# A change to a kernel

A Trainium2 kernel in raw Bass. Each change is traced through the code before it is run; then its result is given, and at the end why.

## The inputs

From the reference program:

~~~python
kernel_name = 'mk_seq_postln_d1_jaxref_r4_2a0948'
_drawn_inputs = setup_inputs
def setup_inputs(seed: int=0):
    np.random.seed(seed)
    _w = jnp.asarray
    def _L0_attn_setup():
        import jax, jax.numpy as jnp
        import numpy as np
        N_EMBD = 256
        N_HEAD = 16
        HEAD_DIM = N_EMBD // N_HEAD
        ROPE_BASE = 10000.0
        def _apply_rotary(x, cos, sin):
            x1, x2 = (x[..., 0::2], x[..., 1::2])
            return jnp.concatenate([x1 * cos - x2 * sin, x1 * sin + x2 * cos], axis=-1)
        key = jax.random.key(seed)
        k1, k2, k3, k4 = jax.random.split(key, 4)
        B, T, C = (4, 256, N_EMBD)
        x = jax.random.normal(k1, (B, T, C), dtype=jnp.float32)
        Wqkv = jax.random.normal(k2, (C, 3 * C), dtype=jnp.float32) * (1.0 / np.sqrt(C))
        Wproj = jax.random.normal(k3, (C, C), dtype=jnp.float32) * (1.0 / np.sqrt(C))
        cascade_w = jnp.ones((N_HEAD - 1,), dtype=jnp.float32) * 0.1
        return {'x': x, 'Wqkv': Wqkv, 'Wproj': Wproj, 'cascade_w': cascade_w}
    _L0_attn_in = _L0_attn_setup()
    def _L0_ffn_setup():
        import jax, jax.numpy as jnp
        import numpy as np
        B, S, H, I, E = (2, 1024, 256, 128, 8)
        key = jax.random.key(seed)
        ks = jax.random.split(key, 5)
        scale_h = 1.0 / np.sqrt(H)
        scale_i = 1.0 / np.sqrt(I)
        return {'hidden_states': jax.random.normal(ks[0], (B, S, H), dtype=jnp.float32), 'gate_w': jax.random.normal(ks[1], (E, H), dtype=jnp.float32) * scale_h, 'w_gate': jax.random.normal(ks[2], (E, I, H), dtype=jnp.float32) * scale_h, 'w_up': jax.random.normal(ks[3], (E, I, H), dtype=jnp.float32) * scale_h, 'w_down': jax.random.normal(ks[4], (E, H, I), dtype=jnp.float32) * scale_i}
    _L0_ffn_in = _L0_ffn_setup()
    _d = {'L0_attn_x': _L0_attn_in['x'], 'L0_attn_Wqkv': _L0_attn_in['Wqkv'], 'L0_attn_Wproj': _L0_attn_in['Wproj'], 'L0_attn_cascade_w': _L0_attn_in['cascade_w'], 'L0_ffn_gate_w': _L0_ffn_in['gate_w'], 'L0_ffn_w_gate': _L0_ffn_in['w_gate'], 'L0_ffn_w_up': _L0_ffn_in['w_up'], 'L0_ffn_w_down': _L0_ffn_in['w_down']}
    _x0 = _d['L0_attn_x']
    _d['L0_attn_x'] = jax.random.normal(jax.random.fold_in(jax.random.key(seed), 1), (16, 1024, 256), dtype=_x0.dtype)
    del _x0
    return _d
def setup_inputs(seed=0):
    import zlib
    import numpy as np
    out = dict(_drawn_inputs(seed))
    spreads = {'L0_attn_cascade_w': (0.10000000149011612, 0.2)}
    factors = {}
    for name, (base, spread) in spreads.items():
        noise = np.random.default_rng([zlib.crc32(name.encode()), seed]).standard_normal(out[name].shape)
        drawn = base * np.exp(spread * noise) if base else spread * noise
        out[name] = jnp.asarray(drawn.astype(out[name].dtype))
    for name, factor in factors.items():
        out[name] = (out[name] * factor).astype(out[name].dtype)
    return out
~~~

## The kernel

This version passes the check below. Parts that the changes do not touch are left out, as marked.

~~~python
import numpy as np
import concourse.bass as bass
from concourse import mybir
F32 = mybir.dt.float32
BF16 = mybir.dt.bfloat16
I32 = mybir.dt.int32
ALU = mybir.AluOpType
EXP = mybir.ActivationFunctionType.Exp
TANH = mybir.ActivationFunctionType.Tanh
COPY = mybir.ActivationFunctionType.Copy
IDENTITY = mybir.ActivationFunctionType.Identity
AX = mybir.AxisListType
P = 128
# ... lines 14 to 18 left out
    def wait_ge(self, sem, value):
        if value > self.passed.get(id(sem), 0):
            self.passed[id(sem)] = value
            self.e.wait_ge(sem, value)
class Stage:
    def __init__(self, kind, key, hold=0, frees=False, after=()):
        self.kind, self.key, self.hold, self.frees, self.after = kind, key, hold, frees, tuple(after)
        self.bank, self.before, self.era = None, None, None
def block_kernel(nc, x, xt, wqkv, wproj, wproj_t, cascade, gate, experts, ident_d, identb_d, mask_d, window_d, prefix_d,
                 cos_d, sin_d, tile_no_d, expert_no_d, row_no_d, block_no_d, iota_d, zeros_d, out):
    from contextlib import ExitStack
    B, T, C = xt.shape[0], xt.shape[2], xt.shape[1]
    NH = 16
    HD = C // NH
    STACK_LOADS = 6
    TB = T // P
    KT = C // P
    HPT = P // HD
    SLOTS = 4
    GROUPS = B // SLOTS
    UNITS = B * NH
    BLOCKS = UNITS * TB
    SPAN = HPT * SLOTS
# ... lines 42 to 52 left out
    E = experts.shape[0] // P
    I = P
    WROW = experts.shape[1]
    GTOK = SLOTS * T
    GBLK = GTOK // P
    TILES = GBLK + E - 1
    NTOK = B * T
    ROW = C + 1
    EPS = 1e-5
    LN2 = 0.6931471805599453
    WB = 512
    STRIP = 32
# ... lines 65 to 68 left out
    NET = 4
# ... lines 70 to 106 left out
    RUN = {g: 4 if g < GROUPS - 1 else 8 for g in range(GROUPS)}
# ... lines 108 to 134 left out
        was = [k for k in range(i) if LOADS[k][0] == LOADS[i][0]]
# ... lines 136 to 152 left out
    def value_job(n):
        m = n // 2
        r, slot = divmod(m, SLOTS)
        room = (("pv", ((r - 1) * SPAN - SLOTS + slot, TB - 1)),) if r >= 2 else ()
# ... lines 157 to 166 left out
        job, quads = [], list(quads)
# ... lines 168 to 196 left out
    ROUTE_OPS = 14
    HOT = 4
    def route_job(g):
        all_hot = tuple(("f_hot", g * QUADS + q) for q in range(QUADS))
        job = [Stage("r_count", g, hold=1.2, after=all_hot), Stage("r_copy", g, frees=True)]
        job += [Stage("r_op", (g, k)) for k in range(ROUTE_OPS)]
        job += [Stage("r_tile", (g, k)) for k in range(3)]
        for m in range(GBLK // HOT):
            job += [Stage("r_hot", (g, m), after=(("r_sum", (g, m - 2)),) if m >= 2 else ()),
                    Stage("r_sum", (g, m), hold=0 if m else 9.0)]
        job += [Stage("r_take", g, frees=True), Stage("r_ids", g)]
        return job
    def tile_job(g, r):
        tiles = list(range(r, TILES, RUN[g]))
        ahead = list(range(r, TILES, RUN[g - 1])) if g and r < RUN[g - 1] else []
        stored = tuple(("f_store", g * QUADS + q) for q in range(QUADS))
        job = [Stage("t_gather", (g, tiles[0]),
                     after=stored + (("r_ids", g),) + tuple(("t_stat", (g - 1, j)) for j in ahead[-1:]))]
        for m, j in enumerate(tiles):
            n = (g, j)
            if m or g < GROUPS - 1:
                job.append(Stage("t_weights", n))
            if m + 1 < len(tiles):
                job.append(Stage("t_gather", (g, tiles[m + 1])))
            if m >= BATCH:
                out_before = (("t_out", (g, out_ahead(g, j))),)
            else:
                out_before = tuple(("t_out", (g - 1, k)) for k in ahead[-BATCH:])
            job += [Stage("t_scale", n, after=(("t_gather", n),)), Stage("t_turn", n, hold=1.2), Stage("t_turned", n, frees=True),
                    Stage("t_gu", n, hold=2.4, after=(("t_weights", n),)), Stage("t_tanh", n), Stage("t_gate", n),
                    Stage("t_up", n, frees=True),
                    Stage("t_down", n, hold=1.2), Stage("t_add", n, frees=True, after=out_before), Stage("t_stat", n)]
        return job
    def norm_batches(g):
        if g == GROUPS - 1:
            return [tuple(range(j, min(j + LAST_BATCH, TILES))) for j in range(0, TILES, LAST_BATCH)]
        return [tuple(tiles[m:m + BATCH]) for tiles in (list(range(r, TILES, RUN[g])) for r in range(RUN[g]))
                for m in range(0, len(tiles), BATCH)]
    def out_ahead(g, j):
        return j - RUN[g] * BATCH
    def norm_job(g, of):
        b = (g, of)
        return ([Stage("t_aggr", b, after=tuple(("t_stat", (g, j)) for j in of)),
# ... lines 240 to 267 left out
        f_weigh=("DVE", 0.12), r_count=("PE", 0.23), r_copy=("DVE", 0.55), r_op=("DVE", 0.25), r_tile=("DVE", 1.4),
# ... lines 269 to 273 left out
    MOVES = dict(
        tables=("SP", 2, 1 << 20), x_load=("SP", 1, 1 << 20), constants=("SP", 14, 1 << 20), qk_send=("SP", 1, 393216), f_load=("SP", 2, 1 << 19),
        f_early=("SP", 2, 786432), f_x=("SP", 1, 1 << 19), f_store=("SP", 1, 526336), t_weights=("SP", 4, 393216),
        stack=("SP", 1, 65536), hout=("SP", 1, 65536), last_out=("SP", 4, 65536), rows_out=("SP", 3.4, 16384),
# ... lines 278 to 280 left out
    def timetable():
# ... lines 282 to 450 left out
        done = {}
        bank_until = {b: 0.0 for b in range(POOL_BANKS)}
        bank_of, side_held = {}, set()
        over = [False]
# ... lines 455 to 527 left out
        def heads(engine, more=0):
# ... lines 529 to 543 left out
        def fits(engine, t, busy):
            after = lateness(engine, t + busy)
# ... lines 546 to 548 left out
        def begin(job, rank):
            active.append(job)
            since[id(job)] = max(engine_free["ACT"], 0.0)
            job_rank[id(job)] = rank
            kept.append(job)
            return job
# ... lines 555 to 603 left out
        def choose(engine, anyhow):
            free = engine_free[engine]
            crit = None
            for n, o in heads(engine):
                t = known(*o)
                if t is None:
                    continue
                if o[0] in ("rows", "fill_a"):
                    b = min(bank_until.values())
                    if b == float("inf"):
                        continue
                    t = max(t, b)
                t = max(t, free)
                rank = (0, due(*o)) if t <= free + 1e-9 else (1, t)
                if crit is None or rank < crit[0]:
                    crit = (rank, t, n, o)
            best = None
            for job in active:
                s = job[0]
                if side_engine(s) != engine:
                    continue
                t = side_known(s, job)
                if t is None:
                    continue
                b = None
                if s.hold:
                    b, t = bank_for(s, t)
                    if b is None:
                        continue
                t = max(t, free)
                if crit is not None and (t > crit[1] or (t == crit[1] and engine in ("PE", "DVE", "POOL"))):
                    continue
                rank = (0 if t <= free + 1e-9 else 1, t if t > free + 1e-9 else 0, first_rank(s) if of_first(s) else -2 if holds(s) else job_rank[id(job)])
                if best is not None and rank >= best[0]:
                    continue
                if engine != "ACT" and not anyhow and not of_first(s) and t - since[id(job)] < (HOLDING if holds(s) else OVERDUE) and not fits(engine, t, side_time(s)):
                    continue
# ... lines 641 to 709 left out
        def turn(x_):
# ... lines 711 to 744 left out
            if x_ > 3 and (x_ - 2) % (NH * SLOTS) == 0:
                g = (x_ - 3) // (NH * SLOTS)
                if g < GROUPS - 1:
                    waiting["finish", g] = [begin(finish_job(g, range(f, QUADS, 2)), 1) for f in range(2)]
            if 0 <= UNITS - 2 - x_ < EARLY:
                begin([Stage("f_early", (GROUPS - 1) * QUADS + EARLY - 1 - (UNITS - 2 - x_),
                             after=(last_out(GROUPS - 1, NH // 2 - 1), last_out(GROUPS - 1, NH // 2 - 2)))], 1)
# ... lines 752 to 760 left out
        def onward():
            for g in range(GROUPS - 1):
                if ("finish", g) in waiting and not any(waiting["finish", g]) and not any(waiting.get(("tiles", g - 1), [])):
                    del waiting["finish", g]
                    waiting["route", g] = [begin(route_job(g), 1)]
                if ("route", g) in waiting and not any(waiting["route", g]):
                    del waiting["route", g]
                    waiting["tiles", g] = [begin(job, 2 + g) for job in tile_jobs(g)]
        def after_attention():
            over[0] = True
            g = GROUPS - 1
            ended = max(engine_free["ACT"], engine_free["DVE"])
            for b in range(POOL_BANKS, 7):
                bank_until[b] = ended
                used_by[b] = ("attention", 0)
            begin(route_job(g), 0)
            for r_ in range(RUN[g]):
                ahead = list(range(r_, TILES, RUN[g - 1])) if r_ < RUN[g - 1] else []
                begin([Stage("t_weights", (g, r_), after=(("r_op", (g, ROUTE_OPS - 1)),) + tuple(
                    ("t_stat", (g - 1, j)) for j in ahead[-1:]))], 1)
            for job in tile_jobs(g):
                begin(job, 2 + g)
        turn(0)
        next_turn = 1
        while True:
            guessed.clear()
            due_by.clear()
            if at["ACT", 0] == len(main) and not over[0]:
                turn(UNITS + 2)
                after_attention()
            options = []
            for anyhow in (False, True):
                for n, engine in enumerate(ENGINES):
                    c = choose(engine, anyhow)
                    if c is not None:
                        options.append((c[0], n, engine, c))
# ... lines 797 to 814 left out
        for kind, key in placed:
# ... lines 816 to 818 left out
    orders, nth, total = timetable()
# ... lines 820 to 822 left out
    TILE_OF = {(g, j): (j % RUN[g], j // RUN[g]) for g in range(GROUPS) for j in range(TILES)}
    ctx = ExitStack()
    with ctx:
# ... lines 826 to 843 left out
        w_qkv = sb("w_qkv", [P, KT, 3 * C])
# ... lines 845 to 860 left out
        A_RING, B_RING = ring_places(A_LONG, NEG), ring_places(B_LONG, NET)
        att_a = sb("att_a", [P, A_RING[NEG]])
        NORM_COLS = 6 + 2 + 3 + 1
        RUNNER_COLS = 2 * ROW + 2 * C + 2 * P + WROW + BATCH * (C + NORM_COLS)
# ... lines 865 to 869 left out
        q_stack = sb("q_stack", [P, 2, SLOTS, T], BF16)
        k_stack = sb("k_stack", [P, 2, SLOTS, T], BF16)
        att_t = sb("att_t", [P, B_RING[NET]])
# ... lines 873 to 894 left out
        class Columns:
            def __init__(self, name, width, ap=None):
                self.ap, self.at = (sb(name, [P, width])[:, :] if ap is None else ap), 0
            def take(self, *shape):
                n = 1
                for d in shape:
                    n *= d
                ap = self.ap[:, self.at:self.at + n]
                self.at += n
                return ap if len(shape) == 1 else ap.rearrange("p (a b) -> p a b", b=shape[1])
        FINISHER_COLS = KT * WB + 4 * ROW + 4 * NORM_COLS + 4 * (2 * E + 2)
        class Norm:
            def __init__(self, cols, n):
                self.stats, self.moments, self.newton = cols.take(n, 6), cols.take(n, 2), cols.take(3, n)
                self.rstd = cols.take(n)
        class Finisher:
            def __init__(self, name, ap=None):
                cols = Columns(f"finisher_{name}", FINISHER_COLS, ap)
                self.ho = cols.take(KT, WB)
                self.x2 = cols.take(4, ROW)
                self.norm = Norm(cols, 4)
                self.logit, self.cand = cols.take(4, E), cols.take(4, E)
                self.top, self.top_e = cols.take(4), cols.take(4)
                self.in_sig, self.x_sig, self.out_sig = (signal(f"s_{k}_{name}") for k in ("in", "x", "out"))
        class Runner:
            def __init__(self, name, ap=None):
                cols = Columns(f"runner_{name}", RUNNER_COLS, ap)
                self.xs = [cols.take(ROW) for _ in range(2)]
                self.xw, self.xwT = cols.take(C), cols.take(C)
                self.half, self.hiddenT = cols.take(P), cols.take(P)
                w = self.w_all = cols.take(WROW)
                self.w_gu = w[:, 0:KT * 2 * I].rearrange("p (k g i) -> p k g i", k=KT, g=2)
                self.w_down = w[:, KT * 2 * I:WROW]
                self.y = cols.take(BATCH, C)
                self.norm = Norm(cols, BATCH)
                self.w_sig = signal(f"s_w_{name}")
                self.xs_sig = [signal(f"s_xs{i}_{name}") for i in range(2)]
                self.out_sig = [signal(f"s_out{i}_{name}") for i in range(BATCH)]
        v_cols = v_sb[:, :, :, :].rearrange("p a b c -> p (a b c)")
        finishers = [Finisher(f"f{i}") for i in range(2)]
        finishers += [Finisher(f"p{i}", of_proj[:, i * FINISHER_COLS:(i + 1) * FINISHER_COLS]) for i in range(EARLY - 2)]
        finishers += [Finisher(name, stack[:, :, :, :].rearrange("p a b c -> p (a b c)").bitcast(F32))
                      for name, stack in (("q", q_stack), ("k", k_stack))]
        last_cols = Columns("last_norms", TILES * NORM_COLS, of_proj[:, (EARLY - 2) * FINISHER_COLS:FOR_PROJ])
        assert (EARLY - 2) * FINISHER_COLS + TILES * NORM_COLS <= FOR_PROJ
        last_norms = {of: Norm(last_cols, len(of)) for of in norm_batches(GROUPS - 1)}
        def norm_of(b):
            g, of = b
            return last_norms[of] if g == GROUPS - 1 else runner_of((g, of[0])).norm
        runners = [Runner(f"r{i}", runner_cols[i]) for i in range(4)]
        runners += [Runner(f"v{i}", v_cols[:, i * RUNNER_COLS:(i + 1) * RUNNER_COLS]) for i in range(3)]
        runners.append(Runner("a", att_a[:, 0:RUNNER_COLS]))
        FIN_OF, fin_jobs = {}, {f: [] for f in range(QUADS)}
        for g in range(GROUPS):
            for q in range(QUADS):
                f = finisher_no(g, q)
                fin_jobs[f].append(g * QUADS + q)
                FIN_OF[g * QUADS + q] = (f, len(fin_jobs[f]))
        run_jobs = {r: [] for r in range(8)}
        for g in range(GROUPS):
            for j in range(TILES):
                run_jobs[j % RUN[g]].append((g, j))
        RUN_NO = {n: k for r in run_jobs for k, n in enumerate(run_jobs[r])}
        XS, xs_used = {}, {}
        gathers = {}
        for r in run_jobs:
            for n in run_jobs[r]:
                b = TILE_OF[n][1] % 2
                xs_used.setdefault((r, b), []).append(n)
                gathers[n] = len(xs_used[r, b])
                XS[n] = (b, xs_used[r, b][-2] if gathers[n] > 1 else None)
        BATCH_OF = {(g, j): (g, of) for g in range(GROUPS) for of in norm_batches(g) for j in of}
        def runner_of(n):
            return runners[TILE_OF[n][0]]
        def y_of(n):
            return runner_of(n).y[:, TILE_OF[n][1] % BATCH, :]
        def outs(r, q, until):
            return len([n for n in run_jobs[r] if TILE_OF[n][1] % BATCH == q and n < until])
        def earlier(n):
            r, k = TILE_OF[n][0], RUN_NO[n]
            return run_jobs[r][k - 1] if k else None
        onehot = sb("onehot", [P, GBLK, E], BF16)
        count = sb("count", [P, 2, GBLK * E])
        upto = sb("upto", [P, GBLK, E])
# ... lines 979 to 1002 left out
        s_a_filled, s_b_filled = signal("s_a_filled"), signal("s_b_filled")
        s_max = signal("s_max")
        s_exp_a, s_exp_b = signal("s_exp_a"), signal("s_exp_b")
        s_pv = signal("s_pv")
# ... lines 1007 to 1030 left out
        DONE_PV = BLOCKS
        def wait_bank(pe, before):
# ... lines 1033 to 1039 left out
            elif kind == "attention":
                pe.wait_ge(s_exp_b, BLOCKS)
# ... lines 1042 to 1049 left out
        def tensor_program(engine):
# ... lines 1051 to 1065 left out
            def fill_b(u, p):
# ... lines 1067 to 1077 left out
                engine.matmul(scores[:, base:base + P], mask[:, :], identb[:, :], start=False, stop=True,
                              skip_group_check=True).then_inc(s_b_filled, 1)
            def att_v(u, p):
# ... lines 1081 to 1090 left out
                for c in range(P // STRIP):
                    made = engine.matmul(pv[32 * c:32 * c + 32, 0:2 * P].rearrange("p (n r) -> p n r", r=STRIP)[:, j:TB, :], lhsT,
                                         w[:, 0:TB - j, c * STRIP:(c + 1) * STRIP], start=(j == 0), stop=(p == TB - 1),
                                         skip_group_check=True)
                made.then_inc(s_pv, 1)
            for stage in orders["PE"]:
                    kind, n = stage.kind, stage.key
                    room = bank_ap(stage.bank) if stage.bank is not None else None
# ... lines 1099 to 1106 left out
                    elif kind == "rows":
# ... lines 1108 to 1111 left out
                        engine.transpose(room[0:TURNED, 0:P // 2].bitcast(BF16), bits[:, :], identb[:, :]).then_inc(s_rows, 1)
                    elif kind in ("qk_a", "qk_b"):
# ... lines 1114 to 1122 left out
                        made = engine.matmul(room, w_qkv[:, k, col:col + P], xT[x_room(load)[0]][:, k, c % 2 * WB:(c % 2 + 1) * WB],
                                             start=(k == 0), stop=(k == KT - 1))
                        if k == KT - 1:
                            made.then_inc(s["qk_b"], 1)
                    elif kind in ("v_a", "v_b"):
# ... lines 1128 to 1134 left out
                        for j in (0, 1) if kind == "v_a" else (2, 3):
                            for k in range(KT):
                                t0 = (4 * quad + j) * P
                                made = engine.matmul(room[:, j * P:(j + 1) * P], xT[x_room(load)[0]][:, k, t0:t0 + P],
                                                     w_qkv[:, k, col:col + P], start=(k == 0), stop=(k == KT - 1))
                        if kind == "v_b":
                            made.then_inc(s["v_b"], 1)
                    elif kind in ("f_pa", "f_pb"):
# ... lines 1143 to 1147 left out
                        for k in range(KT):
                            tile = 2 * two + j
                            made = engine.matmul(room[:, j * C:(j + 1) * C], f.ho[:, k, tile * P:(tile + 1) * P],
                                                 w_proj[:, k, :], start=(k == 0), stop=(k == KT - 1))
                        if j == 1:
                            made.then_inc(s["f_pb"], 1)
                    elif kind == "w_mean":
# ... lines 1155 to 1157 left out
                        for k in range(KT):
                            made = engine.matmul(room[:, 0:STRIP], mean_of, w_gate[:, k, :], start=(k == 0), stop=(k == KT - 1))
                        made.then_inc(s["w_mean"], 1)
                    elif kind == "w_fold":
                        pe.wait_ge(s["w_center"], 1)
                        wait_bank(pe, stage.before)
                        for half in range(KT):
                            for k in range(KT):
                                made = engine.matmul(room[:, half * STRIP:(half + 1) * STRIP], w_proj_t[:, k, half * P:(half + 1) * P],
                                                     w_gate[:, k, :], start=(k == 0), stop=(k == KT - 1))
                        made.then_inc(s["w_fold"], 1)
                    elif kind == "g_x":
# ... lines 1170 to 1173 left out
                        for j in range(4):
                            for k in range(KT):
                                tokens = xT[x_room(load)[0]][:, k, :].rearrange("p (q n t) -> p q n t", q=2, n=4)[:, :, j, :]
                                made = engine.matmul(room[j * STRIP:(j + 1) * STRIP, 0:2 * P].rearrange("p (q t) -> p q t", q=2),
                                                     w_gate[:, k, :], tokens, start=(k == 0), stop=(k == KT - 1),
                                                     skip_group_check=True)
                        made.then_inc(s["g_x"], 1)
                    elif kind == "f_gate":
# ... lines 1182 to 1185 left out
                        for j in range(4):
                            for k in range(KT):
                                tokens = f.ho[:, k, :].rearrange("p (c n r) -> p c n r", c=4, n=4)[:, :, j, :]
                                made = engine.matmul(room[j * STRIP:(j + 1) * STRIP, 0:P].rearrange("p (c r) -> p c r", c=4),
                                                     w_fold[:, k, :], tokens, start=(k == 0), stop=(k == KT - 1),
                                                     skip_group_check=True)
                        made.then_inc(s["f_gate"], 1)
                    elif kind == "r_count":
                        pe.wait_ge(s["f_hot"], QUADS * (n + 1))
                        wait_bank(pe, stage.before)
                        for k in range(2):
                            made = engine.matmul(room[:, k * GBLK * E:(k + 1) * GBLK * E], prefix[:, k * P:(k + 1) * P],
                                                 onehot[:, :, :].rearrange("p n e -> p (n e)"), start=True, stop=True)
                        made.then_inc(s["r_count"], 1)
                    elif kind == "r_sum":
# ... lines 1201 to 1204 left out
                        for k in range(HOT):
                            b = m * HOT + k
                            made = engine.matmul(room[:, 0:2 * TILES], row_hot[:, m % 2, k, :],
                                                 tile_hot[:, b, :, :].rearrange("p a t -> p (a t)"),
                                                 start=(b == 0), stop=(b == GBLK - 1))
                        made.then_inc(s["r_sum"], 1)
                    elif kind == "t_turn":
                        r = runner_of(n)
                        pe.wait_ge(s["t_scale"], nth["t_scale", n])
                        wait_bank(pe, stage.before)
                        for k in range(KT):
                            made = engine.transpose(room[:, k * P:(k + 1) * P], r.xw[:, k * P:(k + 1) * P], ident[:, :])
                        made.then_inc(s["t_turn"], 1)
                    elif kind == "t_gu":
                        r = runner_of(n)
                        pe.wait_ge(s["t_turned"], nth["t_turned", n])
                        pe.wait_ge(r.w_sig, 16 * (RUN_NO[n] + 1))
                        wait_bank(pe, stage.before)
                        for two in range(2):
                            for k in range(KT):
                                made = engine.matmul(room[:, two * P:(two + 1) * P], r.w_gu[:, k, two, :],
                                                     r.xwT[:, k * P:(k + 1) * P], start=(k == 0), stop=(k == KT - 1))
                        made.then_inc(s["t_gu"], 1)
                    elif kind == "t_down":
                        r = runner_of(n)
                        pe.wait_ge(s["t_up"], nth["t_up", n])
                        wait_bank(pe, stage.before)
                        engine.matmul(room[:, 0:C], r.hiddenT, r.w_down, start=True, stop=True).then_inc(s["t_down"], 1)
        def load_x(line, engine, n):
            r, slot = divmod(LOADS[n][1], SLOTS)
            k, was = x_room(n)[0], x_before(n)
            if was is not None:
                _, m, whats, _ = LOADS[was]
                if whats != "qk":
                    line.wait_ge(s["v_b"], nth["v_b", 2 * m + 1])
                if whats != "v":
                    line.wait_ge(s["qk_b"], nth["qk_b", 4 * m + 3])
                    if with_gate(m):
                        line.wait_ge(s["g_x"], nth["g_x", m])
            engine.dma_start(xT[k], xt[r // KT * SLOTS + slot].rearrange("(k p) t -> p k t", p=P)).then_inc(s_xt[k], 16)
        def scalar_program(engine):
# ... lines 1246 to 1252 left out
            def exp_b(u, p):
# ... lines 1254 to 1257 left out
                act.wait_ge(s_pv, k - NET + 1)
                act.wait_ge(s_b_filled, k + 1)
                engine.activation(att_t[:, ring:ring + end - base], scores[:, base:end], EXP,
                                  accum_out=col_sum[:, n, j:j + 1]).then_inc(s_exp_b, 1)
            for stage in orders["ACT"]:
                    kind, n = stage.kind, stage.key
                    room = bank_ap(stage.bank) if stage.bank is not None else None
# ... lines 1265 to 1282 left out
                    elif kind == "v_move":
                        m, quad = n // 2, n % 2
                        r, slot = m // SLOTS, m % SLOTS
                        act.wait_ge(s["v_b"], nth["v_b", n])
                        if r >= 2:
                            act.wait_ge(s_pv, ((r - 1) * SPAN - SLOTS + slot + 1) * TB)
                        engine.copy(v_sb[:, r % 2, slot, quad * WB:(quad + 1) * WB], room).then_inc(s["v_move"], 1)
# ... lines 1290 to 1300 left out
                    elif kind == "t_norm":
# ... lines 1302 to 1304 left out
                        for k, j in enumerate(n[1]):
                            y_ = y_of((n[0], j))
                            made = engine.activation(y_, y_, IDENTITY, bias=norm.newton[:, 0, k:k + 1], scale=norm.rstd[:, k:k + 1])
                        made.then_inc(s["t_norm"], 1)
                    elif kind == "t_turned":
# ... lines 1310 to 1314 left out
                        engine.copy(runner_of(n).xwT, room[:, 0:C]).then_inc(s["t_turned"], 1)
                    elif kind == "t_scale":
# ... lines 1317 to 1321 left out
                        engine.activation(r.xw, r.xs[b][:, 0:C], COPY, scale=r.xs[b][:, C:ROW]).then_inc(s["t_scale"], 1)
                    elif kind == "t_tanh":
# ... lines 1324 to 1327 left out
                        engine.activation(r.half, room[:, 0:P], TANH, scale=0.5).then_inc(s["t_tanh"], 1)
        def vector_program(engine):
            dve = Line(engine)
            own = [0]
            def chained(made):
                made.then_inc(s_dve, 1)
# ... lines 1334 to 1339 left out
            def newton_step(norm, sem, shift):
# ... lines 1341 to 1345 left out
                made = engine.scalar_tensor_tensor(out=norm.rstd, in0=a_, scalar=1.5, in1=y_, op0=ALU.add, op1=ALU.mult)
                if shift:
                    dve.wait_ge(s_dve, chained(made))
                    made = engine.scalar_tensor_tensor(out=a_, in0=norm.moments[:, :, 0], scalar=-1.0, in1=norm.rstd, op0=ALU.mult,
                                                       op1=ALU.mult)
                made.then_inc(sem, 1)
            engine.memset(bits[:, :], 0.0).then_inc(s_set_up, 1)
            engine.memset(mean_of, 1.0 / C).then_inc(s_set_up, 1)
# ... lines 1354 to 1383 left out
            for stage in orders["DVE"]:
                    kind, n = stage.kind, stage.key
                    room = bank_ap(stage.bank) if stage.bank is not None else None
# ... lines 1387 to 1393 left out
                    elif kind == "o_move":
                        _, h, slot = coords(n)
                        dve.wait_ge(s_pv, (n + 1) * TB)
                        dve.wait_ge(s_hout[h % 2], 64 * (head(n) // 2))
                        engine.tensor_copy(o_sb[:, h % 2, slot, :], pv[:, 0:2 * P]).then_inc(s_oev, 1)
                    elif kind == "qk_turn":
                        cols = slice(n % 2 * WB, (n % 2 + 1) * WB)
                        dve.wait_ge(s["qk_b"], nth["qk_b", n])
# ... lines 1402 to 1407 left out
                        engine.stream_shuffle(crossed, room, SWAP).then_inc(s["qk_turn"], 1)
# ... lines 1409 to 1424 left out
                    elif kind == "f_add":
                        q, two = n
# ... lines 1427 to 1430 left out
                        engine.tensor_tensor(y_, room.rearrange("p (n c) -> p n c", n=2), y_, ALU.add).then_inc(s["f_add"], 1)
                    elif kind == "f_stat":
                        q, two = n
# ... lines 1434 to 1462 left out
                    elif kind == "w_folded":
                        dve.wait_ge(s["w_fold"], 1)
                        engine.tensor_copy(w_fold[:, :, :].rearrange("p k e -> p (k e)"), room[:, 0:KT * STRIP]).then_inc(
                            s["w_folded"], 1)
                    elif kind == "g_turn":
# ... lines 1468 to 1470 left out
                        engine.transpose(g_room[:, :], room[:, 0:2 * P]).then_inc(s["g_turn"], 1)
# ... lines 1472 to 1478 left out
                    elif kind == "f_across":
# ... lines 1480 to 1482 left out
                        engine.transpose(f.ho[:, 0, 0:P], room[:, 0:P]).then_inc(s["f_across"], 1)
# ... lines 1484 to 1645 left out
                        engine.tensor_tensor(out_id[:, n % 2, :], of_token[:, 0, :], number[:, 0, :], ALU.add).then_inc(s["r_ids"], 1)
# ... lines 1647 to 1670 left out
                    elif kind == "t_add":
                        r, b, (g, j) = runner_of(n), XS[n][0], n
                        dve.wait_ge(s["t_down"], nth["t_down", n])
                        if RUN_NO[n] >= BATCH:
                            dve.wait_ge(r.out_sig[TILE_OF[n][1] % BATCH], 16 * outs(TILE_OF[n][0], TILE_OF[n][1] % BATCH, n))
                        engine.tensor_tensor(y_of(n), room[:, 0:C], r.xs[b][:, 0:C], ALU.add).then_inc(s["t_add"], 1)
# ... lines 1677 to 1680 left out
                    elif kind == "t_norm":
                        norm = norm_of(n)
                        dve.wait_ge(s["t_newton"], nth["t_newton", n])
                        for k, j in enumerate(n[1]):
                            y_ = y_of((n[0], j))
                            made = engine.tensor_scalar(y_, y_, norm.moments[:, k, 0:1], norm.rstd[:, k:k + 1],
                                                        ALU.subtract, ALU.mult)
                        made.then_inc(s["t_norm"], 1)
        def pool_program(engine):
            pool = Line(engine)
            own = [0]
            def small(made):
                made.then_inc(s_small, 1)
# ... lines 1694 to 1751 left out
            for stage in orders["POOL"]:
# ... lines 1753 to 1761 left out
                    elif kind == "qk_cross" or kind == "qk_sin" and stage.era == 0:
                        cols = slice(n % 2 * WB, (n % 2 + 1) * WB)
# ... lines 1764 to 1793 left out
                    elif kind == "t_gather":
                        g, j = n
                        r, (b, was) = runner_of(n), XS[n]
                        pool.wait_ge(s["r_ids"], g + 1)
                        if TILE_OF[n][0] == 7:
                            pool.wait_ge(s_exp_a, BLOCKS)
                        if n == (0, 0):
                            last = max(m for room, m, whats, _ in LOADS if room == 1)
                            pool.wait_ge(s["v_b"], nth["v_b", 2 * last + 1])
# ... lines 1803 to 1805 left out
                        if TILE_OF[n][0] >= 4:
                            pool.wait_ge(s_pv, DONE_PV)
                        if was:
                            pool.wait_ge(s["t_add"], nth["t_add", was])
                        engine.indirect_dma_start(
                            out=r.xs[b][:, :], out_offset=None, in_=x2_rows[g],
                            in_offset=bass.IndirectOffsetOnAxis(ap=in_id[:, g % 2, j:j + 1], axis=0)).then_inc(r.xs_sig[b], 16)
                    elif kind == "t_out":
                        r, j = runner_of(n), n[1]
                        pool.wait_ge(s["t_norm"], nth["t_norm", BATCH_OF[n]])
                        engine.indirect_dma_start(
# ... lines 1817 to 1819 left out
                            oob_is_err=False).then_inc(r.out_sig[TILE_OF[n][1] % BATCH], 16)
        def sync_program(engine):
            sp = Line(engine)
            def load(dst, src):
                engine.dma_start(dst, src).then_inc(s_loaded, 16)
            engine.dma_start(w_qkv[:, :, :], wqkv.rearrange("(k p) n -> p k n", p=P)).then_inc(s_w_qkv, 16)
# ... lines 1826 to 1851 left out
            def load_stack(hh, slot, n):
                group, h = divmod(hh, NH)
                r, par = group * KT + h // HPT, h % 2
                if hh >= 2:
                    sp.wait_ge(s_b_filled, blocks_done((hh - 2) * SLOTS + slot, TB - 1))
                sp.wait_ge(s_set_up, READY)
                for b in range(NPARTS):
                    sp.wait_ge(s_parts[b], 16 * len(range(b, 4 * (r * SLOTS + slot + 1), NPARTS)))
# ... lines 1860 to 1863 left out
            def load_zeros(par, slot):
                engine.dma_start(k_stack[ROWS_QK:ROWS_A, par, slot, :], zeros_d).then_inc(s_stack[par][slot], 16)
            def load_rows(n):
# ... lines 1867 to 1870 left out
                sp.wait_ge(f.out_sig, 16 * (job - 1))
                engine.dma_start(f.x2[:, :, 0:C], x[g * SLOTS + slot, quad]).then_inc(f.x_sig, 16)
            for stage in orders["SP"]:
# ... lines 1874 to 1878 left out
                    elif kind == "hout":
                        u, c = n
                        group, h, _ = coords(u)
                        sp.wait_ge(s_oev, u + 1)
                        engine.dma_start(head_out[group, c, h], o_sb[32 * c:32 * c + HD, h % 2, :, :]).then_inc(s_hout[h % 2], 16)
                    elif kind == "last_out":
                        group, h, slot = coords(n)
                        sp.wait_ge(s_oev, n + 1)
# ... lines 1887 to 1889 left out
                    elif kind == "rows_out":
                        half_rows = NPART * TB
                        u, w = n - 1, n - 3
                        sp.wait_ge(s_rows_out, n)
# ... lines 1894 to 1901 left out
                    elif kind == "tables":
                        half = n % KT
                        if n:
                            sp.wait_ge(s["qk_sin"], 16 * n)
# ... lines 1906 to 1909 left out
                    elif kind == "qk_send":
# ... lines 1911 to 1914 left out
                        sp.wait_ge(s["qk_third"], nth["qk_third", n])
# ... lines 1916 to 1918 left out
                    elif kind in ("f_early", "f_load"):
# ... lines 1920 to 1928 left out
                        for k in range(2):
                            sp.wait_ge(s_hout[k], 64 * (heads - (k if kind == "f_load" and g == GROUPS - 1 else 0)))
                        if kind == "f_load" and g == GROUPS - 1:
                            sp.wait_ge(s_last[slot], 64)
                        if job > 1:
                            sp.wait_ge(s["f_logit"], nth["f_logit", fin_jobs[fi][job - 2]])
                        if 2 <= fi < EARLY:
                            for k in range(NPARTS):
                                sp.wait_ge(s_parts[k], 16 * len(range(k, 16 * ROUNDS, NPARTS)))
                            sp.wait_ge(s["v_b"], total["v_b"])
                        elif fi >= EARLY:
                            sp.wait_ge(s_b_filled, BLOCKS)
                        for k in now:
                            engine.dma_start(
                                f.ho[:, k, :].rearrange("p (c t) -> p c t", t=P),
                                head_out[g, :, k * HPT:(k + 1) * HPT, :, slot, half].rearrange(
                                    "c h d t -> (h d) c t")).then_inc(f.in_sig, 16)
                        if kind == "f_early":
                            load_rows(n)
                    elif kind == "f_x":
                        load_rows(n)
                    elif kind == "t_weights":
                        g, j = n
                        r, was = runner_of(n), earlier(n)
                        sp.wait_ge(s["r_weights"], g + 1)
                        if TILE_OF[n][0] >= 4:
                            sp.wait_ge(s_pv, DONE_PV)
                        if TILE_OF[n][0] == 7:
                            sp.wait_ge(s_exp_a, BLOCKS)
                        if was:
                            sp.wait_ge(s["t_down"], nth["t_down", was])
                        first = engine.value_load(weight_id[0:1, g % 2, j:j + 1], min_val=0, max_val=(E - 1) * P)
                        engine.dma_start(r.w_all, experts[bass.ds(first, P), :]).then_inc(r.w_sig, 16)
                    elif kind == "f_store":
                        f = finishers[FIN_OF[n][0]]
                        g, q = divmod(n, QUADS)
                        sp.wait_ge(s["f_weigh"], nth["f_weigh", n])
                        sp.wait_ge(s["f_norm"], nth["f_norm", (n, 3)])
                        engine.dma_start(x2_rows[g][q * WB:(q + 1) * WB, :].rearrange("(n p) c -> p n c", p=P),
                                         f.x2[:, :, :]).then_inc(f.out_sig, 16)
            for k in range(2):
                sp.wait_ge(s_hout[k], 64 * ((NH // 2) * GROUPS - k))
            for k in range(NPARTS):
                sp.wait_ge(s_parts[k], 16 * len(range(k, 16 * ROUNDS, NPARTS)))
            for slot in range(SLOTS):
                sp.wait_ge(s_last[slot], 64)
            for k, f in enumerate(finishers):
                sp.wait_ge(f.out_sig, 16 * len(fin_jobs[k]))
            for k, r in enumerate(runners):
                for q in range(BATCH):
                    sp.wait_ge(r.out_sig[q], 16 * outs(k, q, (GROUPS, 0)))
# ... lines 1980 to 1998 left out
def lay_out(x, wqkv, wproj, cascade, gate, w_gate, w_up, w_down):
    x, wqkv, wproj, cascade, gate, w_gate, w_up, w_down = (
        np.ascontiguousarray(a) for a in (x, wqkv, wproj, cascade, gate, w_gate, w_up, w_down))
    B, T, C = x.shape
    E, I, _ = w_gate.shape
    NH, SLOTS = cascade.shape[0] + 1, 4
    HD = C // NH
    GBLK = SLOTS * T // P
    TILES = GBLK + E - 1
# ... lines 2008 to 2017 left out
    arrays = dict(
# ... lines 2019 to 2022 left out
        experts=np.ascontiguousarray(np.concatenate([
# ... lines 2024 to 2038 left out
~~~

## The check

Each version is built for the chip and then run in the instruction-level simulator with its race detector on. The run must end, and the outputs must be finite and agree with the reference within bounds. A version can fail by a data race, a semaphore race, a deadlock, NaN or inf, wrong values, a read of memory that it has not written, or a refusal by the build. The simulator fills memory that was never written with NaN and refuses most reads of bytes that still belong to an earlier tile.

## Change 1, to the kernel above

~~~diff
--- before.py
+++ after.py
@@ -214,8 +214,10 @@
                      after=stored + (("r_ids", g),) + tuple(("t_stat", (g - 1, j)) for j in ahead[-1:]))]
         for m, j in enumerate(tiles):
             n = (g, j)
-            if m or g < GROUPS - 1:
+            if g < GROUPS - 1:
                 job.append(Stage("t_weights", n))
+            elif m and m + 1 < len(tiles):
+                job.append(Stage("t_weights", (g, tiles[m + 1])))
             if m + 1 < len(tiles):
                 job.append(Stage("t_gather", (g, tiles[m + 1])))
             if m >= BATCH:
@@ -778,6 +780,8 @@
                 ahead = list(range(r_, TILES, RUN[g - 1])) if r_ < RUN[g - 1] else []
                 begin([Stage("t_weights", (g, r_), after=(("r_op", (g, ROUTE_OPS - 1)),) + tuple(
                     ("t_stat", (g - 1, j)) for j in ahead[-1:]))], 1)
+            for r_ in range(RUN[g]):
+                begin([Stage("t_weights", (g, RUN[g] + r_), after=(("r_op", (g, ROUTE_OPS - 1)),))], 1.5)
             for job in tile_jobs(g):
                 begin(job, 2 + g)
         turn(0)
@@ -922,9 +926,7 @@
                 self.xs = [cols.take(ROW) for _ in range(2)]
                 self.xw, self.xwT = cols.take(C), cols.take(C)
                 self.half, self.hiddenT = cols.take(P), cols.take(P)
-                w = self.w_all = cols.take(WROW)
-                self.w_gu = w[:, 0:KT * 2 * I].rearrange("p (k g i) -> p k g i", k=KT, g=2)
-                self.w_down = w[:, KT * 2 * I:WROW]
+                self.w_room = [cols.take(WROW)]
                 self.y = cols.take(BATCH, C)
                 self.norm = Norm(cols, BATCH)
                 self.w_sig = signal(f"s_w_{name}")
@@ -944,6 +946,13 @@
         runners = [Runner(f"r{i}", runner_cols[i]) for i in range(4)]
         runners += [Runner(f"v{i}", v_cols[:, i * RUNNER_COLS:(i + 1) * RUNNER_COLS]) for i in range(3)]
         runners.append(Runner("a", att_a[:, 0:RUNNER_COLS]))
+        def halves(cols, first):
+            return [cols[:, first + k * WROW:first + (k + 1) * WROW] for k in range(2)]
+        q_cols, k_cols = (stack[:, :, :, :].rearrange("p a b c -> p (a b c)").bitcast(F32) for stack in (q_stack, k_stack))
+        second_room = halves(w_qkv[:, :, :].rearrange("p k n -> p (k n)"), 0) + halves(q_cols, FINISHER_COLS) + halves(
+            k_cols, FINISHER_COLS) + halves(att_t, 0)
+        for r, room in zip(runners, second_room):
+            r.w_room.append(room)
         FIN_OF, fin_jobs = {}, {f: [] for f in range(QUADS)}
         for g in range(GROUPS):
             for q in range(QUADS):
@@ -955,6 +964,12 @@
             for j in range(TILES):
                 run_jobs[j % RUN[g]].append((g, j))
         RUN_NO = {n: k for r in run_jobs for k, n in enumerate(run_jobs[r])}
+        W_BUF, W_BEFORE = {}, {}
+        for r in run_jobs:
+            for n in run_jobs[r]:
+                b = TILE_OF[n][1] % 2 if n[0] == GROUPS - 1 else 0
+                same = [k for k in run_jobs[r] if k < n and W_BUF[k] == b]
+                W_BUF[n], W_BEFORE[n] = b, same[-1] if same else None
         XS, xs_used = {}, {}
         gathers = {}
         for r in run_jobs:
@@ -966,6 +981,10 @@
         BATCH_OF = {(g, j): (g, of) for g in range(GROUPS) for of in norm_batches(g) for j in of}
         def runner_of(n):
             return runners[TILE_OF[n][0]]
+        def w_gu(n):
+            return runner_of(n).w_room[W_BUF[n]][:, 0:KT * 2 * I].rearrange("p (k g i) -> p k g i", k=KT, g=2)
+        def w_down(n):
+            return runner_of(n).w_room[W_BUF[n]][:, KT * 2 * I:WROW]
         def y_of(n):
             return runner_of(n).y[:, TILE_OF[n][1] % BATCH, :]
         def outs(r, q, until):
@@ -1222,14 +1241,14 @@
                         wait_bank(pe, stage.before)
                         for two in range(2):
                             for k in range(KT):
-                                made = engine.matmul(room[:, two * P:(two + 1) * P], r.w_gu[:, k, two, :],
+                                made = engine.matmul(room[:, two * P:(two + 1) * P], w_gu(n)[:, k, two, :],
                                                      r.xwT[:, k * P:(k + 1) * P], start=(k == 0), stop=(k == KT - 1))
                         made.then_inc(s["t_gu"], 1)
                     elif kind == "t_down":
                         r = runner_of(n)
                         pe.wait_ge(s["t_up"], nth["t_up", n])
                         wait_bank(pe, stage.before)
-                        engine.matmul(room[:, 0:C], r.hiddenT, r.w_down, start=True, stop=True).then_inc(s["t_down"], 1)
+                        engine.matmul(room[:, 0:C], r.hiddenT, w_down(n), start=True, stop=True).then_inc(s["t_down"], 1)
         def load_x(line, engine, n):
             r, slot = divmod(LOADS[n][1], SLOTS)
             k, was = x_room(n)[0], x_before(n)
@@ -1949,16 +1968,22 @@
                         load_rows(n)
                     elif kind == "t_weights":
                         g, j = n
-                        r, was = runner_of(n), earlier(n)
+                        r, b, was = runner_of(n), W_BUF[n], W_BEFORE[n]
                         sp.wait_ge(s["r_weights"], g + 1)
                         if TILE_OF[n][0] >= 4:
                             sp.wait_ge(s_pv, DONE_PV)
                         if TILE_OF[n][0] == 7:
                             sp.wait_ge(s_exp_a, BLOCKS)
+                        if b:
+                            sp.wait_ge(s_pv, DONE_PV)
+                            sp.wait_ge(s_b_filled, BLOCKS)
+                            sp.wait_ge(s["qk_b"], total["qk_b"])
+                            sp.wait_ge(s["v_b"], total["v_b"])
+                        sp.wait_ge(r.w_sig, 16 * RUN_NO[n])
                         if was:
                             sp.wait_ge(s["t_down"], nth["t_down", was])
                         first = engine.value_load(weight_id[0:1, g % 2, j:j + 1], min_val=0, max_val=(E - 1) * P)
-                        engine.dma_start(r.w_all, experts[bass.ds(first, P), :]).then_inc(r.w_sig, 16)
+                        engine.dma_start(r.w_room[b], experts[bass.ds(first, P), :]).then_inc(r.w_sig, 16)
                     elif kind == "f_store":
                         f = finishers[FIN_OF[n][0]]
                         g, q = divmod(n, QUADS)
~~~

### Trace

1. Hunks in order.
 - `tile_job`: last group no longer places its own tile's `t_weights`; tile m ≥ 1 places the one for `tiles[m + 1]`.
 - `after_attention`: eight new one-stage jobs, `t_weights` for `(g, RUN[g] + r_)`, rank 1.5.
 - `Runner`: `w_all`, `w_gu`, `w_down` become `w_room[0]`, same width.
 - `second_room`: slices of `w_qkv`, `q_stack`, `k_stack`, `att_t`.
 - `W_BUF`, `W_BEFORE`: room number and previous user.
 - helpers `w_gu(n)`, `w_down(n)`.
 - PE `t_gu`, `t_down`: operands through the helpers.
 - SP `t_weights`: new waits, and room `b` as destination.

2. Sizes. C=256, KT=2, I=128, E=8. An expert row has KT·2·I + C = 768 columns, so WROW=768. SLOTS=4 and T=1024 give GTOK=4096, GBLK=32, TILES=39, GROUPS=4, and the last group has RUN=8. Runners 0 to 6 own five last-group tiles, and runner 7 owns four: 7, 15, 23, 31.

3. Is every last-group weight load placed exactly once? Runner 0 has tiles 0, 8, 16, 24, 32. Tile 0 comes from the old early job and tile 8 from the new one. At m=0 neither branch fires. At m=1 tile 16 is placed, at m=2 tile 24, at m=3 tile 32; at m=4 `m + 1 < len(tiles)` is false. Runner 7: 7, 15, then 23 at m=1 and 31 at m=2, none at m=3. Each `t_gu` has a `t_weights` for its `after`. Earlier groups still place one per tile, and the count is complete.

4. Do the second rooms fit? `w_qkv` is [P, 2, 768], flat 1536 fp32, cut into 0:768 and 768:1536 for runners 0 and 1: exact. Each stack is 2·4·1024 = 8192 bf16, or 4096 fp32. NORM_COLS=12, so FINISHER_COLS = 1024 + 1028 + 48 + 72 = 2172. The halves are 2172:2940 and 2940:3708, inside 4096 and above finisher `q` or `k`. `att_t` needs 1536 columns. Its width `B_RING[NET]` is set in lines left out, but `exp_b` writes one block at a ring place and `att_v` reads `w[:, 0:TB - j]`, up to eight 128-column pieces at j=0, with a ring of four places. If j walks upwards, four blocks are 1024+896+768+640 = 3328 columns. The printed lines point to enough room without proving it.

5. Operand legality: the slices are SBUF, 128 partitions from partition 0, contiguous, and fp32 after the same bitcast that the finishers use. Stationary `w_gu(n)[:, k, two, :]` is 128 by 128, and moving `w_down(n)` is 256 wide. The shapes match the old ones.

6. Room choice, runner 0. Groups 0 to 2 always take b=0, with `W_BEFORE` the previous tile. (3,0): index 0, b=0, previous is the runner's last group-2 tile. (3,8): b=1, previous None. (3,16): b=0, previous (3,0). (3,24): b=1, previous (3,8). (3,32): b=0, previous (3,16). The comprehension reads `W_BUF[k]` only for k < n, all assigned. `sp.wait_ge(s["t_down"], nth["t_down", was])` frees the room, because `t_down` is the last matmul reading it and PE matmuls complete in order. (3,16) is placed after tile 0's `t_stat` in its job, so that wait is met by earlier work.

7. Is a second room still in attention use when (3,8+r) lands? The `if b:` waits cover it. `w_qkv` is read by the qk and v matmuls: totals of `qk_b` and `v_b`, each on the last matmul of its pair. The stacks are read by the fills: `s_b_filled` ≥ 2048 is also what the q and k finishers wait on. The stack DMAs end before the fills that consume them. `att_t`: ACT writes it before PE's value matmuls read it, and `s_pv` follows those reads. All of these are finished before `r_weights` reaches 4, which needs the last group's routing, so they add no cycle.

8. Could two weight DMAs share `w_sig` in flight? The Trainium skill (DMA: Bandwidth & Descriptors) says a mixed count can pass before the earlier transfer has landed. New line: `sp.wait_ge(r.w_sig, 16 * RUN_NO[n])`. Runner 4 has no earlier tiles: (3,4) waits for 0, which `Line` drops; (3,12) waits for 16; (3,20) waits for 32. PE's wait for (3,4) is 16, for (3,12) 32. The second DMA is issued only once all 16 increments of the first arrived, so each PE threshold belongs to one transfer. That closes the race.

9. The same line needs SP to issue a runner's loads in `RUN_NO` order. If (3,8+r) stood before (3,r), SP would wait on an increment that it issues later itself: a hang. Both are separate jobs. For runners 4 to 7, `ahead` is empty and both have only the final `r_op` as `after`. `choose` ranks by `(0 or 1, t, job_rank)`; at equal readiness 1 beats 1.5, so the order holds.

10. Runners 0 to 3: (3,r) additionally needs `("t_stat", (2, ahead[-1]))`, and (3,8+r) does not. If that stat came after the last-group `r_op`, (3,8+r) would be chosen first. When do group-2 tiles run? `finish` 2 begins at x_=194 of 256 units, its route and tiles follow, and some sixty units of attention remain. The last `r_op` needs all eight last-group `f_hot`, the count, and fourteen ops after attention ended. So group 2's stats most likely lie far earlier. The durations and `side_known` are in lines left out, so this remains a conditional hang rather than one shown.

11. Can (3,16+r) overtake (3,8+r)? It follows tile 0's `t_stat`, whose gather needs `r_ids`, placed after `r_op` and the hot/sum stages. (3,8+r) is ready at `r_op`, so it goes first. `value_load` is still once per tile, used by the next DMA.

12. Weighing. The capacities that can be added fit, reuse is guarded by `t_down`, and the borrowed attention buffers are guarded by four waits. The riskiest new access is the load of (3,8+r) into borrowed memory while attention could still read it, closed by the waits under `if b:`. The residual danger is the SP order of step 10, a deadlock if group 2's tiles run very late, then hidden uses of `att_t`. No certain fault appears, so the forecast is a pass.

Verdict before the run: it passes the check (chance of passing: 77 in 100).

### Result

The version deadlocked.

~~~text
DeadlockException: Deadlock detected!
simulate(): machine quiescent with 25 timeline(s) still parked — deadlock:
  Core 0: SP waits for an instruction of its own.
  Core 0: SP is stuck at I-72935 (TensorLoad, kernel.py:1985): s_w_r3 (Sem139) is 384 and must be >= 448. SP I-72947 (DMACopy, kernel.py:1986) would add 16, but comes 4 instructions after this wait, on the same engine; 7 more instructions would add to it.
  Core 0: DVE is stuck at I-54946 (TensorScalarPtr, kernel.py:1681): s_t_tanh (Sem247) is 118 and must be >= 119. ACT I-39108 (Activation, kernel.py:1347) 
~~~

## Trying a fix

Step 10 found it: `s_w_r3` at 384 counts 24 loads, while 448, or `16 * RUN_NO[n]` with 28, belongs to (3, 11), placed before (3, 3). Each advance load must name its predecessor; the `tile_job` load gets the same edge. The message is cut at ACT.

~~~diff
--- before.py
+++ after.py
@@ -218,5 +218,5 @@
                 job.append(Stage("t_weights", n))
             elif m and m + 1 < len(tiles):
-                job.append(Stage("t_weights", (g, tiles[m + 1])))
+                job.append(Stage("t_weights", (g, tiles[m + 1]), after=(("t_weights", n),)))
             if m + 1 < len(tiles):
                 job.append(Stage("t_gather", (g, tiles[m + 1])))
@@ -782,5 +782,5 @@
                     ("t_stat", (g - 1, j)) for j in ahead[-1:]))], 1)
             for r_ in range(RUN[g]):
-                begin([Stage("t_weights", (g, RUN[g] + r_), after=(("r_op", (g, ROUTE_OPS - 1)),))], 1.5)
+                begin([Stage("t_weights", (g, RUN[g] + r_), after=(("t_weights", (g, r_)),))], 1.5)
             for job in tile_jobs(g):
                 begin(job, 2 + g)
~~~

Each last-group load now depends on its runner's previous one, and the first still depends on the final routing operation and group 2's last stat, so SP should issue them in `RUN_NO` order. `t_gu` already uses a `t_weights` dependency across jobs, so the form is supported. The remaining risks are a changed timetable and a hidden use of `att_t` or another borrowed room in lines left out, which the deadlock may have hidden. A pass is more likely than not. Chance of passing: 80 in 100.

The patched version passed the check.

The pass bears out the placement order as the fault and cures it, keeping the second rooms and early loads. It gives up placing a runner's later last-group load ahead of the one before it. No run tested the `tile_job` edge alone, and the patched version was not run on a chip. "the first still depends on [...] group 2's last stat" holds for runners 0 to 3 alone; for the others `ahead` is empty.

## Why change 1 failed

A wait cannot be met by a later instruction of the same in-order engine. The rule comes from the code and the message. Before the change, SP had no wait on `r.w_sig` here, and each runner's second last-group load stood in its tile job, behind the first tile's `t_stat`. Both protections went at once. A chip's SP would hang too (not run).

The trace in hindsight. Step 10 found the right hazard, then dismissed it: "group 2's stats most likely lie far earlier". It started group 2's tiles from `finish` 2 at x_=194. `onward` holds route 2 until `not any(waiting.get(("tiles", g - 1), []))`, so once group 1's tile jobs have begun, all 39 of its tiles must be placed first, and then route 2 itself. No step weighed that line. How late it made group 2 rests on durations in lines left out. The neighbouring job's `("t_stat", (g - 1, j)) for j in ahead[-1:]` was a printed sign that group 2 can outlast the last `r_op`.

The message goes further. At most 114 tanh increments can come from groups 0 to 2 with three of runner 3's tiles unloaded, so 118 means that at least four last-group tiles had already passed their tanh.

Step 12 named the SP order only as a residual danger, ranked it below the borrowed buffers, and still forecast a pass. Step 8's race argument is sound, but its example was runner 4, where no earlier group exists. The patched version's pass raised no fault over the borrowed rooms.

To carry over. When a prefetch gains a wait for all earlier loads on its own semaphore, check that every one of those loads is sure to be placed first, by a dependency or by a proof from the schedule. A sibling's dependency that the new job leaves out needs a proof from the schedule, not an estimate.
